# A change to a kernel

A Trainium2 kernel in raw Bass. Each change is traced through the code before it is run; then its result is given, and at the end why.

## The kernel

This version passes the check below. Parts that the changes do not touch are left out, as marked.

~~~python
from contextlib import ExitStack
import concourse.bass as bass
from concourse import mybir
ALU = mybir.AluOpType
ACT = mybir.ActivationFunctionType
AX = mybir.AxisListType
F32 = mybir.dt.float32
BF16 = mybir.dt.bfloat16
F16 = mybir.dt.float16
I32 = mybir.dt.int32
P = 128
FP8_MAX = 448.0
FP8_EPS = 1e-12
EPS = 1e-5
EPS_ACT = 1e-5
EPS_W = 1e-8
Q_MAX = 127.0
ROUND = float(2**23 + 0x6600)
HALF_OFF = 1536.0
EXP_BITS = 0x7F800000
MANT_HALF = 0x00400000
UP = float(2**20)
LEAST = 1.5 * 2.0**14
def gated_fp8_bitnet(nc, x, ctx, mask, g_x, g_f, w1, b1, w2, b2, out):
    B, S, D = x.shape
    F = w1.shape[0]
    J = S // P
    KD = D // P
    KF = F // P
    T = B * J
# ... lines 31 to 36 stand in the diff
    ctx_rows = ctx.rearrange("b (k p) n -> b p k n", p=P)
    w1_rows = w1.rearrange("(c p) d -> p c d", p=P)
    w2_rows = w2.rearrange("(c p) f -> p c f", p=P)
    with ExitStack() as es:
        def sb(name, shape, dt=F32):
            return es.enter_context(nc.sbuf_tensor(name, shape, dt))
        def pb(name, shape, dt=F32):
            return es.enter_context(nc.psum_tensor(name, shape, dt))
        def sem(name):
            return es.enter_context(nc.semaphore(name))
        x_sb = sb("x_sb", [P, B, J, D])
        ctx_sb = sb("ctx_sb", [P, B, KD, D])
        w1_sb = sb("w1_sb", [P, KF, D])
# ... lines 50 to 56 stand in the diff
        nident_b = sb("nident_b", [P, P], BF16)
        ident_h = sb("ident_h", [P, P], F16)
        ones_f = sb("ones_f", [P, P])
        minus_half = sb("minus_half", [P, J])
        off_col = sb("off_col", [P, 1])
# ... lines 62 to 67 left out
        xn = sb("xn", [P, B, J, D])
        part_max = sb("part_max", [P, 2, B])
        part_max2 = sb("part_max2", [P, 2])
        amax2 = sb("amax2", [2, 1])
        amax_diag = sb("amax_diag", [2, 2])
# ... lines 73 to 79 stand in the diff
        w_abs = sb("w_abs", [P, 2, 2])
        w_scale = sb("w_scale", [P, 2])
        w_sum = sb("w_sum", [P, 2])
# ... lines 83 to 90 stand in the diff
        w2T = sb("w2T", [P, KF, D], BF16)
        b2_gate = sb("b2_gate", [P, D])
        mask_gate = sb("mask_gate", [P, B, D])
        v = sb("v", [P, 2, 2, J * D])
        v_exp = sb("v_exp", [P, 2, J * D])
        v_big = sb("v_big", [P, 2, J * D])
        nq = sb("nq", [P, 2, B, J, D], BF16)
        xT = sb("xT", [P, 2, J, KD, P], BF16)
        xm = sb("xm", [P, B, J, D])
        x1 = sb("x1", [P, B, J, D])
        x1b = sb("x1b", [P, B, J, D])
        s_stats = sb("s_stats", [P, B, J, 6])
        s_mv = sb("s_mv", [P, B, J, 2])
        s_ve = sb("s_ve", [P, B, J])
        s_rr = sb("s_rr", [P, B, J])
        s_ac = sb("s_ac", [P, B, J])
        s_an = sb("s_an", [P, B, J])
        s_am = sb("s_am", [P, B, J])
        s_inv = sb("s_inv", [P, B, J])
# ... lines 110 to 119 stand in the diff
        hqT = sb("hqT", [P, 2, KF, P], BF16)
        h_sum = sb("h_sum", [P, T])
        h_nm = sb("h_nm", [P, T])
        h_sq = sb("h_sq", [P, T])
        h_ve = sb("h_ve", [P, T])
        h_rr = sb("h_rr", [P, T])
        h_ac = sb("h_ac", [P, T])
        h_am = sb("h_am", [P, T])
        h_inv = sb("h_inv", [P, T])
        h_a = sb("h_a", [P, T])
        h_f = sb("h_f", [P, T])
        y = sb("y", [P, B, J, D])
        p_h = [pb(f"p_h{n}", [P, NH, NB]) for n in range(2)]
        p_hT = pb("p_hT", [P, KF, P], F16)
# ... lines 134 to 140 stand in the diff
        w2_in = [sem(f"w2_in{n}") for n in range(2)]
# ... lines 142 to 147 stand in the diff
        ident_done = sem("ident_done")
        half_done = sem("half_done")
        ident_copies = sem("ident_copies")
        tanh_done = sem("tanh_done")
# ... lines 152 to 155 left out
        xn_done = sem("xn_done")
        part_done = sem("part_done")
        part2_done = sem("part2_done")
        amaxT_done = sem("amaxT_done")
        amax2_done = sem("amax2_done")
        diag_done = sem("diag_done")
        amaxB_done = sem("amaxB_done")
        amax_done = sem("amax_done")
        fscale_done = sem("fscale_done")
        coef_done = sem("coef_done")
        w_abs_done = sem("w_abs_done")
        w_sumB_done = sem("w_sumB_done")
        w_small = sem("w_small")
        w_thr_done = sem("w_thr_done")
        w_tern = sem("w_tern")
        wT_psum = sem("wT_psum")
        wT_done = sem("wT_done")
        mask_gated = sem("mask_gated")
        b2_gated = sem("b2_gated")
        v_done = sem("v_done")
        v_up = sem("v_up")
        v_exp_done = sem("v_exp_done")
        v_big_done = sem("v_big_done")
        nq_done = sem("nq_done")
# ... lines 180 to 186 left out
        s_mv_done = sem("s_mv_done")
        s_ve_done = sem("s_ve_done")
        s_rr_done = sem("s_rr_done")
        x1c_done = sem("x1c_done")
        s_ac_done = sem("s_ac_done")
        s_an_done = sem("s_an_done")
        s_am_done = sem("s_am_done")
        s_inv_done = sem("s_inv_done")
# ... lines 195 to 200 stand in the diff
        uT_psum = sem("uT_psum")
        uT_done = sem("uT_done")
        h_psum = sem("h_psum")
# ... lines 204 to 206 left out
        h_sq_done = sem("h_sq_done")
# ... lines 208 to 218 left out
        y_done = sem("y_done")
        block = es.enter_context(nc.Block())
        @block.sync
        def _(sp):
            for b in range(B):
                sp.dma_start(x_sb[:, b], x_rows[b]).then_inc(x_in[b], 16)
            for b in range(B):
                sp.dma_start(ctx_sb[:, b], ctx_rows[b]).then_inc(ctx_in[b], 16)
            for n in range(2):
                c = KF // 2
# ... lines 229 to 238 stand in the diff
            pool.memset(minus_half[:, :], -0.5).then_inc(half_done, 1)
            pool.memset(off_col[:, :], -HALF_OFF).then_inc(half_done, 1)
            pool.memset(ones_f[:, :], 1.0).then_inc(half_done, 1)
# ... lines 242 to 249 stand in the diff
                pool.wait_ge(x_small, 3 * b + 1)
# ... lines 251 to 261 stand in the diff
                    pool.tensor_tensor(xm[:, b, j], x_sb[:, b, j], mask_gate[:, b], ALU.add).then_inc(xm_done, 1)
            def norm_rows(b):
                pool.wait_ge(s_mv_done, J * (b + 1))
                pool.tensor_scalar(s_ve[:, b], s_mv[:, b, :, 1], 1.0 + EPS, EPS * EPS, ALU.mult, ALU.add)\
# ... lines 266 to 271 stand in the diff
                for j in range(J):
                    pool.tensor_tensor(x1b[:, b, j], x1[:, b, j], b2_gate[:, :], ALU.add).then_inc(x1b_done, 1)
            def hidden_rows(t):
                pool.wait_ge(h_sq_done, t + 1)
                pool.tensor_scalar(h_ve[:, t:t + 1], h_sq[:, t:t + 1], 1.0 / F, EPS, ALU.mult, ALU.add)\
# ... lines 277 to 280 left out
            def hidden_round(t):
                pool.wait_ge(h_a_done, t + 1)
                if t >= 2:
# ... lines 284 to 321 stand in the diff
                    k = m * W_TURNS + n
                    act.wait_ge(wT_psum, k + 1)
                    if m == 0:
                        dst = w1T[:, n // NH, (n % NH) * NB:(n % NH + 1) * NB]
# ... lines 326 to 350 stand in the diff
                    act.wait_ge(hc_done, t - 1)
# ... lines 352 to 365 stand in the diff
                if t >= 2:
                    act.wait_ge(y_psum, t - 1)
# ... lines 368 to 392 stand in the diff
            dve.wait_ge(ident_done, 1)
# ... lines 394 to 449 stand in the diff
                dve.wait_ge(xm_done, J * (b + 1))
                V.scalar_tensor_tensor(out=x1[:, b].rearrange("p j d -> p (j d)"),
                                       in0=p_A[:, :, :].rearrange("p j d -> p (j d)"), scalar=coef[:, 0:1],
                                       in1=xm[:, b].rearrange("p j d -> p (j d)"),
                                       op0=ALU.mult, op1=ALU.add).then_inc(x1_done, 1)
                dve.wait_ge(x1_done, b + 1)
                for j in range(J):
                    V.bn_stats(s_stats[:, b, j], x1[:, b, j]).then_inc(s_stats_done, 1)
# ... lines 458 to 467 stand in the diff
                dve.wait_ge(s_ac_done, b + 1)
                dve.wait_ge(s_rr_done, b + 1)
                V.tensor_tensor(s_an[:, b], s_ac[:, b], s_rr[:, b], ALU.mult).then_inc(s_an_done, 1)
                dve.wait_ge(s_an_done, b + 1)
# ... lines 472 to 497 stand in the diff
                    dve.wait_ge(hq_done, t - 1)
                V.tensor_scalar(hc[:, t % 2], h[:, t % 2], h_nm[:, t:t + 1], None, ALU.add).then_inc(hc_done, 1)
                dve.wait_ge(hc_done, t + 1)
                V.tensor_reduce(h_ac[:, t:t + 1], hc[:, t % 2], AX.X, ALU.max, apply_absolute_value=True)\
                    .then_inc(h_ac_done, 1)
            def hidden_scale(t):
                dve.wait_ge(h_ac_done, t + 1)
                dve.wait_ge(h_rr_done, t + 1)
                V.tensor_scalar(h_am[:, t:t + 1], h_ac[:, t:t + 1], h_rr[:, t:t + 1], EPS_ACT, ALU.mult, ALU.max)\
                    .then_inc(h_am_done, 1)
                dve.wait_ge(h_am_done, t + 1)
                V.reciprocal(h_inv[:, t:t + 1], h_am[:, t:t + 1]).then_inc(h_inv_done, 1)
                V.tensor_scalar(h_f[:, t:t + 1], h_am[:, t:t + 1], w2_gate[:, 0:1], None, ALU.mult).then_inc(h_f_done, 1)
                dve.wait_ge(h_inv_done, t + 1)
                V.tensor_scalar(h_a[:, t:t + 1], h_inv[:, t:t + 1], Q_MAX, h_rr[:, t:t + 1], ALU.mult, ALU.mult)\
                    .then_inc(h_a_done, 1)
            def second_residual(t):
                b, j = t // J, t % J
                dve.wait_ge(y_psum, t + 1)
                dve.wait_ge(h_f_done, t + 1)
# ... lines 518 to 553 stand in the diff
            M = nc.tensor
            pe.wait_ge(ident_done, 1)
            pe.wait_ge(part2_done, 1)
            M.transpose(p_A[0:2, 0, 0:P], part_max2[:, :], ident_f[:, :]).then_inc(amaxT_done, 1)
# ... lines 558 to 573 stand in the diff
                            at = c * D + kd * P
# ... lines 575 to 586 stand in the diff
                pT = p_T[:, 0:J * KD * P // 2].bitcast(BF16).rearrange("p (j k s) -> p j k s", j=J, k=KD)
                for j in range(J):
                    for k in range(KD):
                        mm = M.transpose(pT[:, j, k], nq[:, 0, b, j, k * P:(k + 1) * P], ident_b[:, :])
                mm.then_inc(xT_psum, 1)
                pe.wait_ge(xT_done, b + 1)
                if b >= 1:
                    pe.wait_ge(x1_done, b)
                else:
                    pe.wait_ge(amax_done, 1)
                for j in range(J):
                    for k in range(KD):
                        mm = M.matmul(p_A[:, j], xT[:, b % 2, j, k], nq[:, 1, b, k], start=(k == 0), stop=(k == KD - 1))
                mm.then_inc(a_psum, 1)
            def second_in(b):
                pe.wait_ge(x1q_done, J * (b + 1))
                pT = p_T[:, 0:J * KD * P // 2].bitcast(F16).rearrange("p (j k s) -> p j k s", j=J, k=KD)
                low = x1q[:, :, :].bitcast(F16).rearrange("p j (d e) -> p j d e", e=2)
                for j in range(J):
# ... lines 606 to 615 stand in the diff
                pe.wait_ge(uT_done, b + 1)
                pe.wait_ge(x1qT_done, b + 1)
                if t >= 2:
# ... lines 619 to 628 stand in the diff
                if t >= 1:
                    pe.wait_ge(hT_done, t)
                low = hq[:, t % 2].bitcast(F16).rearrange("p (f e) -> p f e", e=2)
                for c in range(KF):
                    mm = M.transpose(p_hT[:, c], low[:, c * P:(c + 1) * P, 0], ident_h[:, :])
                mm.then_inc(hT_psum, 1)
            def out_product(t):
                pe.wait_ge(hT_done, t + 1)
                if t >= 1:
                    pe.wait_ge(y_done, t)
# ... lines 639 to 664 stand in the diff
    import numpy as _np
# ... lines 666 to 681 left out
~~~

## The check

Each version is built for the chip and then run in the instruction-level simulator with its race detector on. The run must end, and the outputs must be finite and agree with the reference within bounds. A version can fail by a data race, a semaphore race, a deadlock, NaN or inf, wrong values, a read of memory that it has not written, or a refusal by the build. The simulator fills memory that was never written with NaN and refuses most reads of bytes that still belong to an earlier tile. The race detector takes semaphore waits and drains, with what follows from them, as order. Queue order serves between TensorE's matmuls and transposes, except in the row-tile case below; on another engine it does not order a compute instruction's write after an earlier compute instruction's read, whatever the distance. It also counts as data races, when nothing orders them, two engines on one PSUM bank and 32-partition quadrant, reads included; two matmuls from different row tiles of one tiling mode into one bank and quadrant; and two Pool instructions in which different Q7 cores both read or both write the same 16 partitions, the cores being counted from each operand's start partition. A wait on an engine's compute instruction covers its earlier compute instructions. Most reads of SBUF or PSUM bytes last written under another tensor's name are refused, padding included.

## Change 1, to the kernel above

~~~diff
--- before.py
+++ after.py
@@ -31,6 +31,9 @@
     NB = 512
     NH = F // NB
     W_BLOCKS = NB // P
+    PARTS = 3
+    PAIRS = PARTS * PARTS
+    FP = F // P
     W_TURNS = KF * KD // W_BLOCKS
     x_rows = x.rearrange("b (p j) d -> b p j d", j=J)
     out_rows = out.rearrange("b (p j) d -> b p j d", j=J)
@@ -50,7 +53,10 @@
         w2_sb = sb("w2_sb", [P, KD, F])
         mask_sb = sb("mask_sb", [P, B, D])
         gates = sb("gates", [P, 2])
-        b1_row = sb("b1_row", [1, F])
+        b1_sb = sb("b1_sb", [P, FP])
+        b1_rest = sb("b1_rest", [P, PARTS - 1, FP])
+        b1_parts = sb("b1_parts", [P, PARTS, FP], BF16)
+        b1_rows = sb("b1_rows", [PAIRS, F], BF16)
         b2_sb = sb("b2_sb", [P, D])
         ident_f = sb("ident_f", [P, P])
         ident_b = sb("ident_b", [P, P], BF16)
@@ -73,7 +79,6 @@
         amax = sb("amax", [P, 2])
         amax_inv = sb("amax_inv", [P, 2])
         fscale = sb("fscale", [P, 2])
-        fscale_up = sb("fscale_up", [P, 2])
         tanh_g = sb("tanh_g", [P, 2])
         amax_prod = sb("amax_prod", [P, 1])
         coef = sb("coef", [P, 1])
@@ -83,8 +88,9 @@
         w_thr = sb("w_thr", [P, 2])
         w_nthr = sb("w_nthr", [P, 2])
         w_127 = sb("w_127", [P, 2])
+        w1_scale = sb("w1_scale", [P, 1])
         w2_gate = sb("w2_gate", [P, 1])
-        junk = sb("junk", [P, F], BF16)
+        junk = sb("junk", [P, 4, F], BF16)
         w_pos = sb("w_pos", [P, 2, KF * D], BF16)
         w_neg = sb("w_neg", [P, 2, KF * D], BF16)
         w1T = sb("w1T", [P, KD, F], BF16)
@@ -110,10 +116,12 @@
         s_a = sb("s_a", [P, B, J])
         s_f = sb("s_f", [P, B, J])
         s_u = sb("s_u", [P, B, J])
+        s_rest = sb("s_rest", [P, PARTS - 1, J])
+        u_parts = sb("u_parts", [P, J, PARTS, PARTS], BF16)
         x1c = sb("x1c", [P, J, D])
         x1q = sb("x1q", [P, J, D])
         x1qT = sb("x1qT", [P, 2, J, KD, P], BF16)
-        uT = sb("uT", [1, 2, J, P])
+        uT = sb("uT", [PAIRS, 2, J, P], BF16)
         h = sb("h", [P, 2, F])
         hc = sb("hc", [P, 2, F])
         hq = sb("hq", [P, 2, F])
@@ -134,7 +142,8 @@
         p_T = pb("p_T", [P, NB])
         p_A = pb("p_A", [P, J, D])
         p_y = pb("p_y", [P, NB])
-        p_w = [p_h[n // NH][:, n % NH, :] for n in range(2 * NH)]
+        banks = [p_h[n // NH][:, n % NH, :] for n in range(2 * NH)]
+        p_w = [banks, banks[NH:]]
         x_in = [sem(f"x_in{b}") for b in range(B)]
         ctx_in = [sem(f"ctx_in{b}") for b in range(B)]
         w1_in = [sem(f"w1_in{n}") for n in range(2)]
@@ -142,6 +151,9 @@
         gates_in = sem("gates_in")
         mask_in = sem("mask_in")
         b1_in = sem("b1_in")
+        b1_split = sem("b1_split")
+        b1_ready = sem("b1_ready")
+        b1_rows_in = sem("b1_rows_in")
         b2_in = sem("b2_in")
         out_done = sem("out_done")
         c_pool = sem("c_pool")
@@ -195,6 +207,8 @@
         s_a_done = sem("s_a_done")
         s_f_done = sem("s_f_done")
         s_u_done = sem("s_u_done")
+        u_split = sem("u_split")
+        u_ready = sem("u_ready")
         x1q_done = sem("x1q_done")
         x1qT_psum = sem("x1qT_psum")
         x1qT_done = sem("x1qT_done")
@@ -229,10 +243,15 @@
                 sp.dma_start(w1_sb[:, n * c:(n + 1) * c], w1_rows[:, n * c:(n + 1) * c]).then_inc(w1_in[n], 16)
             for n in range(2):
                 sp.dma_start(w2_sb[:, n:n + 1], w2_rows[:, n:n + 1]).then_inc(w2_in[n], 16)
-            for b in range(B):
-                sp.wait_ge(y_done, J * (b + 1))
-                sp.dma_start(out_rows[b], y[:, b]).then_inc(out_done, 16)
-            sp.wait_ge(out_done, 16 * B)
+            sp.wait_ge(b1_ready, PARTS)
+            for m in range(PARTS):
+                for r in range(PARTS):
+                    sp.dma_start(b1_rows[PARTS * r + m:PARTS * r + m + 1, :].rearrange("o (p c) -> o p c", c=FP),
+                                 b1_parts[:, m, :]).then_inc(b1_rows_in, 16)
+            for t in range(T):
+                sp.wait_ge(y_done, t + 1)
+                sp.dma_start(out_rows[t // J, :, t % J], y[:, t // J, t % J]).then_inc(out_done, 16)
+            sp.wait_ge(out_done, 16 * T)
         @block.gpsimd
         def _(pool):
             pool.memset(ident_f[:, :], 0.0).then_inc(c_pool, 1)
@@ -242,8 +261,7 @@
             pool.wait_ge(c_pool, 1)
             pool.affine_select(out=ident_f[:, :], in_=ident_f[:, :], compare_op=ALU.not_equal, fill=1.0,
                                base=0, pattern=[[-1, P]], channel_multiplier=1).then_inc(ident_done, 1)
-            pool.wait_ge(half_done, 1)
-            for b in range(B):
+            def x_rows_scale(b):
                 pool.wait_ge(x_mv_done, J * (b + 1))
                 pool.tensor_scalar(x_ve[:, b], x_mv[:, b, :, 1], EPS, None, ALU.add).then_inc(x_small, 1)
                 pool.tensor_scalar(x_nm[:, b], x_mv[:, b, :, 0], -1.0, None, ALU.mult).then_inc(x_small, 1)
@@ -251,11 +269,25 @@
                 pool.tensor_tensor(x_rstd[:, b], x_ve[:, b], minus_half[:, :], ALU.pow).then_inc(x_small, 1)
                 pool.wait_ge(x_small, 3 * b + 3)
                 pool.tensor_tensor(x_nb[:, b], x_nm[:, b], x_rstd[:, b], ALU.mult).then_inc(x_nb_done, 1)
-            pool.wait_ge(tanh_done, 1)
-            pool.wait_ge(mask_in, 16)
-            pool.tensor_scalar(mask_gate[:, :, :], mask_sb[:, :, :], tanh_g[:, 0:1], None, ALU.mult).then_inc(mask_gated, 1)
-            pool.wait_ge(b2_in, 16)
-            pool.tensor_scalar(b2_gate[:, :], b2_sb[:, :], tanh_g[:, 1:2], None, ALU.mult).then_inc(b2_gated, 1)
+            def bias_parts():
+                pool.wait_ge(b1_in, 16)
+                pool.tensor_copy(b1_parts[:, 0], b1_sb[:, :]).then_inc(b1_ready, 1)
+                pool.wait_ge(b1_ready, 1)
+                pool.tensor_tensor(b1_rest[:, 0], b1_sb[:, :], b1_parts[:, 0], ALU.subtract).then_inc(b1_split, 1)
+                pool.wait_ge(b1_split, 1)
+                pool.tensor_copy(b1_parts[:, 1], b1_rest[:, 0]).then_inc(b1_ready, 1)
+                pool.wait_ge(b1_ready, 2)
+                pool.tensor_tensor(b1_rest[:, 1], b1_rest[:, 0], b1_parts[:, 1], ALU.subtract).then_inc(b1_split, 1)
+                pool.wait_ge(b1_split, 2)
+                pool.tensor_copy(b1_parts[:, 2], b1_rest[:, 1]).then_inc(b1_ready, 1)
+            def scaled_up(b, m):
+                src = (xn, ctx_sb)[m]
+                pool.wait_ge(fscale_done, 1)
+                pool.wait_ge(xn_done, J * (b + 1))
+                if b >= 1:
+                    pool.wait_ge(nq_done, 2 * b + m - 1)
+                pool.tensor_scalar(v_exp[:, m], src[:, b].rearrange("p j d -> p (j d)"), fscale[:, m:m + 1], UP,
+                                   ALU.mult, ALU.mult).then_inc(v_up, 1)
             def residual_in(b):
                 pool.wait_ge(mask_gated, 1)
                 for j in range(J):
@@ -266,6 +298,29 @@
                     .then_inc(s_ve_done, 1)
                 pool.wait_ge(s_ve_done, b + 1)
                 pool.tensor_tensor(s_rr[:, b], s_ve[:, b], minus_half[:, :], ALU.pow).then_inc(s_rr_done, 1)
+            def norm_round(b):
+                pool.wait_ge(s_a_done, b + 1)
+                pool.wait_ge(x1c_done, J * (b + 1))
+                if b >= 1:
+                    pool.wait_ge(x1qT_psum, b)
+                for j in range(J):
+                    pool.tensor_scalar(x1q[:, j], x1c[:, j], s_a[:, b, j:j + 1], ROUND, ALU.mult, ALU.add)\
+                        .then_inc(x1q_done, 1)
+            def scale_parts(b):
+                def three(a):
+                    return a.rearrange("p (j o) -> p j o", o=1).broadcast_to([P, J, PARTS])
+                pool.wait_ge(s_u_done, b + 1)
+                if b >= 1:
+                    pool.wait_ge(uT_psum, b)
+                pool.tensor_copy(u_parts[:, :, 0], three(s_u[:, b])).then_inc(u_split, 1)
+                pool.wait_ge(u_split, 4 * b + 1)
+                pool.tensor_tensor(s_rest[:, 0], s_u[:, b], u_parts[:, :, 0, 0], ALU.subtract).then_inc(u_split, 1)
+                pool.wait_ge(u_split, 4 * b + 2)
+                pool.tensor_copy(u_parts[:, :, 1], three(s_rest[:, 0])).then_inc(u_split, 1)
+                pool.wait_ge(u_split, 4 * b + 3)
+                pool.tensor_tensor(s_rest[:, 1], s_rest[:, 0], u_parts[:, :, 1, 0], ALU.subtract).then_inc(u_split, 1)
+                pool.wait_ge(u_split, 4 * b + 4)
+                pool.tensor_copy(u_parts[:, :, 2], three(s_rest[:, 1])).then_inc(u_ready, 1)
             def residual_out(b):
                 pool.wait_ge(x1_done, b + 1)
                 pool.wait_ge(b2_gated, 1)
@@ -284,38 +339,63 @@
                     pool.wait_ge(hT_psum, t - 1)
                 pool.tensor_scalar(hq[:, t % 2], hc[:, t % 2], h_a[:, t:t + 1], ROUND, ALU.mult, ALU.add)\
                     .then_inc(hq_done, 1)
+            pool.wait_ge(half_done, 1)
             for b in range(B):
+                x_rows_scale(b)
+            bias_parts()
+            pool.wait_ge(tanh_done, 1)
+            pool.wait_ge(mask_in, 16)
+            pool.tensor_scalar(mask_gate[:, :, :], mask_sb[:, :, :], tanh_g[:, 0:1], 1.0, ALU.mult, ALU.mult)\
+                .then_inc(mask_gated, 1)
+            residual_in(0)
+            scaled_up(0, 0)
+            scaled_up(0, 1)
+            pool.wait_ge(b2_in, 16)
+            pool.tensor_scalar(b2_gate[:, :], b2_sb[:, :], tanh_g[:, 1:2], 1.0, ALU.mult, ALU.mult).then_inc(b2_gated, 1)
+            scaled_up(1, 0)
+            scaled_up(1, 1)
+            norm_rows(0)
+            norm_round(0)
+            scale_parts(0)
+            for b in range(1, B):
                 residual_in(b)
-            norm_rows(0)
             residual_out(0)
             for t in range(T):
+                b = t // J + 1
                 hidden_rows(t)
+                if t % J == 0 and b < B:
+                    norm_rows(b)
                 hidden_round(t)
-                if t % J == 0 and t // J + 1 < B:
-                    norm_rows(t // J + 1)
-                    residual_out(t // J + 1)
+                if t % J == 0 and b < B:
+                    norm_round(b)
+                    scale_parts(b)
+                if t % J == 0 and b + 1 < B:
+                    scaled_up(b + 1, 0)
+                    scaled_up(b + 1, 1)
+                if t % J == J - 1 and b < B:
+                    residual_out(b)
         @block.scalar
         def _(act):
             act.dma_start(gates[:, 0:1], g_x.partition_broadcast(P)).then_inc(gates_in, 16)
             act.dma_start(gates[:, 1:2], g_f.partition_broadcast(P)).then_inc(gates_in, 16)
+            act.dma_start(b1_sb[:, :], b1.rearrange("(p c) -> p c", c=FP)).then_inc(b1_in, 16)
             act.dma_start(mask_sb[:, :, :], mask.rearrange("b o n -> (o b) n").partition_broadcast(P)).then_inc(mask_in, 16)
-            act.dma_start(b1_row[:, :], b1.rearrange("(o f) -> o f", o=1)).then_inc(b1_in, 16)
             act.dma_start(b2_sb[:, :], b2.partition_broadcast(P)).then_inc(b2_in, 16)
             act.wait_ge(gates_in, 32)
             nc.scalar.activation(tanh_g[:, :], gates[:, :], ACT.Tanh).then_inc(tanh_done, 1)
-            for b in range(B):
+            nc.scalar.preload_act_table(ACT.Gelu)
+            def normed(b):
                 act.wait_ge(x_nb_done, b + 1)
                 act.wait_ge(x_small, 3 * b + 3)
                 for j in range(J):
                     nc.scalar.activation(xn[:, b, j], x_sb[:, b, j], ACT.Identity, bias=x_nb[:, b, j:j + 1],
                                          scale=x_rstd[:, b, j:j + 1]).then_inc(xn_done, 1)
-            for m, (w, w_in) in enumerate(((w1_sb, w1_in), (w2_sb, w2_in))):
+            def abs_sums(m):
+                w, w_in = ((w1_sb, w1_in), (w2_sb, w2_in))[m]
                 flat = w[:, :, :].rearrange("p c n -> p (c n)")
                 for n in range(2):
                     act.wait_ge(w_in[n], 16)
-                    if m + n:
-                        act.wait_ge(w_abs_done, 2 * m + n)
-                    nc.scalar.activation(junk[:, :], flat[:, n * F:(n + 1) * F], ACT.Abs,
+                    nc.scalar.activation(junk[:, 2 * m + n], flat[:, n * F:(n + 1) * F], ACT.Abs,
                                          accum_out=w_abs[:, m, n:n + 1]).then_inc(w_abs_done, 1)
             def weights_out(m):
                 for n in range(W_TURNS):
@@ -326,25 +406,38 @@
                     else:
                         c = W_BLOCKS // KD
                         dst = w2T[:, n * c:(n + 1) * c, :].rearrange("p c n -> p (c n)")
-                    nc.scalar.activation(dst, p_w[k % len(p_w)], ACT.Copy).then_inc(wT_done, 1)
-            def scaled(b):
+                    nc.scalar.activation(dst, p_w[m][n % len(p_w[m])], ACT.Copy).then_inc(wT_done, 1)
+            def scaled(b, m):
+                src = (xn, ctx_sb)[m]
                 act.wait_ge(fscale_done, 1)
-                for m, src in ((0, xn), (1, ctx_sb)):
-                    k = 2 * b + m
-                    if b >= 2:
-                        act.wait_ge(v_big_done, k - 3)
-                    nc.scalar.activation(v[:, b % 2, m], src[:, b].rearrange("p j d -> p (j d)"), ACT.Copy,
-                                         scale=fscale[:, m:m + 1]).then_inc(v_done, 1)
+                if b >= 2:
+                    act.wait_ge(v_big_done, 2 * (b - 2) + m + 1)
+                nc.scalar.activation(v[:, b % 2, m], src[:, b].rearrange("p j d -> p (j d)"), ACT.Copy,
+                                     scale=fscale[:, m:m + 1]).then_inc(v_done, 1)
             def xT_out(b):
                 act.wait_ge(xT_psum, b + 1)
                 if b >= 2:
                     act.wait_ge(a_psum, b - 1)
                 nc.scalar.activation(xT[:, b % 2].rearrange("p j k s -> p (j k s)"),
                                      p_T[:, 0:J * KD * P // 2].bitcast(BF16), ACT.Copy).then_inc(xT_done, 1)
-            def uT_out(b):
+            def centred(b):
+                act.wait_ge(s_mv_done, J * (b + 1))
+                if b >= 1:
+                    act.wait_ge(x1q_done, J * b)
+                for j in range(J):
+                    nc.scalar.activation(x1c[:, j], x1[:, b, j], ACT.Identity, bias=s_mv[:, b, j, 0:1], scale=-1.0)\
+                        .then_inc(x1c_done, 1)
+            def norm_T_out(b):
+                act.wait_ge(x1qT_psum, b + 1)
+                if b >= 2:
+                    act.wait_ge(h_psum, J * (b - 1))
+                nc.scalar.activation(x1qT[:, b % 2].rearrange("p j k s -> p (j k s)"),
+                                     p_T[:, 0:J * KD * P // 2].bitcast(F16), ACT.Identity,
+                                     bias=off_col[:, 0:1]).then_inc(x1qT_done, 1)
                 act.wait_ge(uT_psum, b + 1)
-                nc.scalar.activation(uT[0:1, b % 2].rearrange("p j s -> p (j s)"), p_T[0:1, NB // 2:NB // 2 + J * P],
-                                     ACT.Copy).then_inc(uT_done, 1)
+                nc.scalar.activation(uT[:, b % 2].rearrange("p j s -> p (j s)"),
+                                     p_T[0:PAIRS, NB // 2:NB // 2 + J * P // 2].bitcast(BF16), ACT.Copy)\
+                    .then_inc(uT_done, 1)
             def gelu(t):
                 act.wait_ge(h_psum, t + 1)
                 if t >= 2:
@@ -352,14 +445,13 @@
                 nc.scalar.activation(h[:, t % 2], p_h[t % 2][:, :, :].rearrange("p a n -> p (a n)"), ACT.Gelu,
                                      scale=s_f[:, t // J, t % J:t % J + 1],
                                      accum_out=h_sum[:, t:t + 1]).then_inc(h_done, 1)
-            def centre(t):
                 act.wait_ge(h_done, t + 1)
                 nc.scalar.mul(h_nm[:, t:t + 1], h_sum[:, t:t + 1], -1.0 / F).then_inc(h_nm_done, 1)
             def squares(t):
                 act.wait_ge(h_nm_done, t + 1)
-                if t >= 1:
-                    act.wait_ge(h_sq_done, t)
-                nc.scalar.activation(junk[:, :], h[:, t % 2], ACT.Square, bias=h_nm[:, t:t + 1],
+                if t >= 2:
+                    act.wait_ge(h_sq_done, t - 1)
+                nc.scalar.activation(junk[:, t % 2], h[:, t % 2], ACT.Square, bias=h_nm[:, t:t + 1],
                                      accum_out=h_sq[:, t:t + 1]).then_inc(h_sq_done, 1)
             def hT_out(t):
                 act.wait_ge(hT_psum, t + 1)
@@ -368,25 +460,41 @@
                 nc.scalar.activation(hqT[:, t % 2].rearrange("p c s -> p (c s)"),
                                      p_hT[:, :, :].rearrange("p c s -> p (c s)"), ACT.Identity,
                                      bias=off_col[:, 0:1]).then_inc(hT_done, 1)
+            for b in range(B):
+                normed(b)
+            abs_sums(0)
+            scaled(0, 0)
+            scaled(0, 1)
+            abs_sums(1)
             act.wait_ge(half_done, 2)
-            scaled(0)
+            xT_out(0)
             weights_out(0)
-            xT_out(0)
-            weights_out(1)
-            scaled(1)
-            uT_out(0)
+            centred(0)
+            scaled(1, 0)
+            scaled(1, 1)
+            norm_T_out(0)
             for t in range(T):
+                b = t // J + 1
                 gelu(t)
-                centre(t)
-                squares(t)
-                b = t // J + 1
-                if t % J == 0 and b < B:
-                    xT_out(b)
+                if t % J == 0:
+                    if b < B:
+                        xT_out(b)
+                    squares(t)
+                    if t >= 1:
+                        hT_out(t - 1)
+                    else:
+                        weights_out(1)
+                    if b < B:
+                        centred(b)
                     if b + 1 < B:
-                        scaled(b + 1)
-                hT_out(t)
-                if t % J == 0 and b < B:
-                    uT_out(b)
+                        scaled(b + 1, 0)
+                        scaled(b + 1, 1)
+                else:
+                    squares(t)
+                    if b < B:
+                        norm_T_out(b)
+                    hT_out(t - 1)
+            hT_out(T - 1)
         @block.vector
         def _(dve):
             V = nc.vector
@@ -394,56 +502,74 @@
             V.tensor_copy(ident_b[:, :], ident_f[:, :]).then_inc(ident_copies, 1)
             V.tensor_copy(ident_h[:, :], ident_f[:, :]).then_inc(ident_copies, 1)
             V.tensor_scalar(nident_b[:, :], ident_f[:, :], -1.0, None, ALU.mult).then_inc(ident_copies, 1)
-            for b in range(B):
+            def x_moments(b):
                 dve.wait_ge(x_in[b], 16)
                 for j in range(J):
                     V.bn_stats(x_stats[:, b, j], x_sb[:, b, j]).then_inc(x_stats_done, 1)
                 for j in range(J):
                     dve.wait_ge(x_stats_done, J * b + j + 1)
                     V.bn_aggr(x_mv[:, b, j], x_stats[:, b, j]).then_inc(x_mv_done, 1)
-            for b in range(B):
+            def x_largest(b):
                 dve.wait_ge(xn_done, J * (b + 1))
                 V.tensor_reduce(part_max[:, 0, b:b + 1], xn[:, b], AX.XY, ALU.max,
                                 apply_absolute_value=True).then_inc(part_done, 1)
+            def ctx_largest(b):
                 dve.wait_ge(ctx_in[b], 16)
                 V.tensor_reduce(part_max[:, 1, b:b + 1], ctx_sb[:, b], AX.XY, ALU.max,
                                 apply_absolute_value=True).then_inc(part_done, 1)
-            dve.wait_ge(part_done, 2 * B)
-            V.tensor_reduce(part_max2[:, :], part_max[:, :, :], AX.X, ALU.max).then_inc(part2_done, 1)
-            dve.wait_ge(amaxT_done, 1)
-            V.tensor_reduce(amax2[:, :], p_A[0:2, 0, 0:P], AX.X, ALU.max).then_inc(amax2_done, 1)
-            dve.wait_ge(amax2_done, 1)
-            V.tensor_scalar(amax_diag[:, :], ident_f[0:2, 0:2], amax2[:, 0:1], None, ALU.mult).then_inc(diag_done, 1)
-            dve.wait_ge(amaxB_done, 1)
-            V.tensor_scalar(amax[:, :], p_A[:, 0, 0:2], FP8_EPS, None, ALU.max).then_inc(amax_done, 1)
-            dve.wait_ge(amax_done, 1)
-            V.reciprocal(amax_inv[:, :], amax[:, :]).then_inc(amax_done, 1)
-            dve.wait_ge(amax_done, 2)
-            V.tensor_scalar(fscale[:, :], amax_inv[:, :], FP8_MAX, None, ALU.mult).then_inc(fscale_done, 1)
-            V.tensor_scalar(fscale_up[:, :], amax_inv[:, :], FP8_MAX, UP, ALU.mult, ALU.mult).then_inc(fscale_done, 1)
-            V.tensor_tensor(amax_prod[:, :], amax[:, 0:1], amax[:, 1:2], ALU.mult).then_inc(amax_done, 1)
-            dve.wait_ge(amax_done, 3)
-            dve.wait_ge(tanh_done, 1)
-            V.scalar_tensor_tensor(out=coef[:, :], in0=amax_prod[:, :], scalar=1.0 / (FP8_MAX * FP8_MAX),
-                                   in1=tanh_g[:, 0:1], op0=ALU.mult, op1=ALU.mult).then_inc(coef_done, 1)
-            def fp8(b):
-                for m, src in ((0, xn), (1, ctx_sb)):
-                    k = 2 * b + m
-                    dve.wait_ge(fscale_done, 2)
-                    V.tensor_scalar(v_exp[:, m], src[:, b].rearrange("p j d -> p (j d)"), fscale_up[:, m:m + 1],
-                                    None, ALU.mult).then_inc(v_up, 1)
-                    dve.wait_ge(v_up, k + 1)
-                    bits = v_exp[:, m].bitcast(I32)
-                    V.tensor_scalar(bits, bits, EXP_BITS, MANT_HALF, ALU.bitwise_and, ALU.bitwise_or)\
-                        .then_inc(v_exp_done, 1)
-                    dve.wait_ge(v_exp_done, k + 1)
-                    dve.wait_ge(v_done, k + 1)
-                    V.scalar_tensor_tensor(out=v_big[:, m], in0=v_exp[:, m], scalar=LEAST, in1=v[:, b % 2, m],
-                                           op0=ALU.max, op1=ALU.add).then_inc(v_big_done, 1)
-                    dve.wait_ge(v_big_done, k + 1)
-                    V.scalar_tensor_tensor(out=nq[:, m, b].rearrange("p j d -> p (j d)"), in0=v_exp[:, m],
-                                           scalar=LEAST, in1=v_big[:, m],
-                                           op0=ALU.max, op1=ALU.subtract).then_inc(nq_done, 1)
+            def fp8_scales():
+                dve.wait_ge(part_done, 2 * B)
+                V.tensor_reduce(part_max2[:, :], part_max[:, :, :], AX.X, ALU.max).then_inc(part2_done, 1)
+                dve.wait_ge(amaxT_done, 1)
+                V.tensor_reduce(amax2[:, :], p_A[0:2, 0, 0:P], AX.X, ALU.max).then_inc(amax2_done, 1)
+                dve.wait_ge(amax2_done, 1)
+                V.tensor_scalar(amax_diag[:, :], ident_f[0:2, 0:2], amax2[:, 0:1], None, ALU.mult).then_inc(diag_done, 1)
+                dve.wait_ge(amaxB_done, 1)
+                V.tensor_scalar(amax[:, :], p_A[:, 0, 0:2], FP8_EPS, None, ALU.max).then_inc(amax_done, 1)
+                dve.wait_ge(amax_done, 1)
+                V.reciprocal(amax_inv[:, :], amax[:, :]).then_inc(amax_done, 1)
+                dve.wait_ge(amax_done, 2)
+                V.tensor_scalar(fscale[:, :], amax_inv[:, :], FP8_MAX, None, ALU.mult).then_inc(fscale_done, 1)
+                V.tensor_tensor(amax_prod[:, :], amax[:, 0:1], amax[:, 1:2], ALU.mult).then_inc(amax_done, 1)
+                dve.wait_ge(amax_done, 3)
+                dve.wait_ge(tanh_done, 1)
+                V.scalar_tensor_tensor(out=coef[:, :], in0=amax_prod[:, :], scalar=1.0 / (FP8_MAX * FP8_MAX),
+                                       in1=tanh_g[:, 0:1], op0=ALU.mult, op1=ALU.mult).then_inc(coef_done, 1)
+            def fp8(b, m):
+                k = 2 * b + m
+                dve.wait_ge(v_up, k + 1)
+                bits = v_exp[:, m].bitcast(I32)
+                V.tensor_scalar(bits, bits, EXP_BITS, MANT_HALF, ALU.bitwise_and, ALU.bitwise_or)\
+                    .then_inc(v_exp_done, 1)
+                dve.wait_ge(v_exp_done, k + 1)
+                dve.wait_ge(v_done, k + 1)
+                V.scalar_tensor_tensor(out=v_big[:, m], in0=v_exp[:, m], scalar=LEAST, in1=v[:, b % 2, m],
+                                       op0=ALU.max, op1=ALU.add).then_inc(v_big_done, 1)
+                dve.wait_ge(v_big_done, k + 1)
+                V.scalar_tensor_tensor(out=nq[:, m, b].rearrange("p j d -> p (j d)"), in0=v_exp[:, m],
+                                       scalar=LEAST, in1=v_big[:, m],
+                                       op0=ALU.max, op1=ALU.subtract).then_inc(nq_done, 1)
+            def weight_scales(m):
+                k = 5 * m
+                dve.wait_ge(w_sumB_done, m + 1)
+                V.tensor_reduce(w_sum[:, m:m + 1], p_y[:, 2 * m:2 * m + 2], AX.X, ALU.add).then_inc(w_small, 1)
+                dve.wait_ge(w_small, k + 1)
+                V.tensor_scalar(w_scale[:, m:m + 1], w_sum[:, m:m + 1], 1.0 / (F * D), EPS_W, ALU.mult, ALU.max)\
+                    .then_inc(w_small, 1)
+                dve.wait_ge(w_small, k + 2)
+                V.tensor_scalar(w_thr[:, m:m + 1], w_scale[:, m:m + 1], 0.5, None, ALU.mult).then_inc(w_small, 1)
+                V.tensor_scalar(w_nthr[:, m:m + 1], w_scale[:, m:m + 1], -0.5, None, ALU.mult).then_inc(w_small, 1)
+                V.tensor_scalar(w_127[:, m:m + 1], w_scale[:, m:m + 1], 1.0 / Q_MAX, None, ALU.mult).then_inc(w_thr_done, 1)
+                dve.wait_ge(w_thr_done, m + 1)
+                if m == 1:
+                    V.tensor_scalar(w2_gate[:, :], w_127[:, 1:2], tanh_g[:, 1:2], None, ALU.mult).then_inc(w_small, 1)
+                else:
+                    V.tensor_copy(w1_scale[:, :], w_127[:, 0:1]).then_inc(w_small, 1)
+                dve.wait_ge(w_small, k + 4)
+            def ternary(m):
+                flat = (w1_sb, w2_sb)[m][:, :, :].rearrange("p c n -> p (c n)")
+                V.tensor_scalar(w_pos[:, m], flat, w_thr[:, m:m + 1], None, ALU.is_gt).then_inc(w_tern, 1)
+                V.tensor_scalar(w_neg[:, m], flat, w_nthr[:, m:m + 1], None, ALU.is_lt).then_inc(w_tern, 1)
             def first_residual(b):
                 dve.wait_ge(a_psum, b + 1)
                 dve.wait_ge(coef_done, 1)
@@ -458,10 +584,7 @@
                 for j in range(J):
                     dve.wait_ge(s_stats_done, J * b + j + 1)
                     V.bn_aggr(s_mv[:, b, j], s_stats[:, b, j]).then_inc(s_mv_done, 1)
-                for j in range(J):
-                    dve.wait_ge(s_mv_done, J * b + j + 1)
-                    V.tensor_scalar(x1c[:, j], x1[:, b, j], s_mv[:, b, j, 0:1], None, ALU.subtract)\
-                        .then_inc(x1c_done, 1)
+            def norm_scale(b):
                 dve.wait_ge(x1c_done, J * (b + 1))
                 V.tensor_reduce(s_ac[:, b], x1c[:, :, :], AX.X, ALU.max, apply_absolute_value=True)\
                     .then_inc(s_ac_done, 1)
@@ -472,26 +595,12 @@
                 V.tensor_scalar(s_am[:, b], s_an[:, b], EPS_ACT, None, ALU.max).then_inc(s_am_done, 1)
                 dve.wait_ge(s_am_done, b + 1)
                 V.reciprocal(s_inv[:, b], s_am[:, b]).then_inc(s_inv_done, 1)
-                dve.wait_ge(w_thr_done, 1)
                 V.tensor_scalar(s_f[:, b], s_am[:, b], w_127[:, 0:1], None, ALU.mult).then_inc(s_f_done, 1)
                 dve.wait_ge(s_inv_done, b + 1)
-                V.scalar_tensor_tensor(out=s_a[:, b], in0=s_inv[:, b], scalar=Q_MAX, in1=s_rr[:, b],
+                V.scalar_tensor_tensor(out=s_a[:, b], in0=s_inv[:, b], scalar=-Q_MAX, in1=s_rr[:, b],
                                        op0=ALU.mult, op1=ALU.mult).then_inc(s_a_done, 1)
                 dve.wait_ge(s_f_done, b + 1)
                 V.reciprocal(s_u[:, b], s_f[:, b]).then_inc(s_u_done, 1)
-                dve.wait_ge(s_a_done, b + 1)
-                if b >= 1:
-                    dve.wait_ge(x1qT_psum, b)
-                for j in range(J):
-                    V.tensor_scalar(x1q[:, j], x1c[:, j], s_a[:, b, j:j + 1], ROUND, ALU.mult, ALU.add)\
-                        .then_inc(x1q_done, 1)
-            def x1qT_out(b):
-                dve.wait_ge(x1qT_psum, b + 1)
-                if b >= 2:
-                    dve.wait_ge(h_psum, J * (b - 1))
-                V.tensor_scalar(x1qT[:, b % 2].rearrange("p j k s -> p (j k s)"),
-                                p_T[:, 0:J * KD * P // 2].bitcast(F16), -HALF_OFF, None, ALU.add)\
-                    .then_inc(x1qT_done, 1)
             def hidden(t):
                 dve.wait_ge(h_nm_done, t + 1)
                 if t >= 2:
@@ -518,36 +627,46 @@
                 dve.wait_ge(x1b_done, t + 1)
                 V.scalar_tensor_tensor(out=y[:, b, j], in0=p_y[:, 0:D], scalar=h_f[:, t:t + 1], in1=x1b[:, b, j],
                                        op0=ALU.mult, op1=ALU.add).then_inc(y_done, 1)
-            fp8(0)
-            dve.wait_ge(w_sumB_done, 1)
-            V.tensor_reduce(w_sum[:, :], p_y[:, 0:4].rearrange("p (m n) -> p m n", n=2), AX.X, ALU.add).then_inc(w_small, 1)
-            dve.wait_ge(w_small, 1)
-            V.tensor_scalar(w_scale[:, :], w_sum[:, :], 1.0 / (F * D), EPS_W, ALU.mult, ALU.max).then_inc(w_small, 1)
-            dve.wait_ge(w_small, 2)
-            V.tensor_scalar(w_thr[:, :], w_scale[:, :], 0.5, None, ALU.mult).then_inc(w_small, 1)
-            V.tensor_scalar(w_nthr[:, :], w_scale[:, :], -0.5, None, ALU.mult).then_inc(w_small, 1)
-            V.tensor_scalar(w_127[:, :], w_scale[:, :], 1.0 / Q_MAX, None, ALU.mult).then_inc(w_thr_done, 1)
-            dve.wait_ge(w_thr_done, 1)
-            V.tensor_scalar(w2_gate[:, :], w_127[:, 1:2], tanh_g[:, 1:2], None, ALU.mult).then_inc(w_small, 1)
-            dve.wait_ge(w_small, 5)
-            for m, w in enumerate((w1_sb, w2_sb)):
-                flat = w[:, :, :].rearrange("p c n -> p (c n)")
-                V.tensor_scalar(w_pos[:, m], flat, w_thr[:, m:m + 1], None, ALU.is_gt).then_inc(w_tern, 1)
-                V.tensor_scalar(w_neg[:, m], flat, w_nthr[:, m:m + 1], None, ALU.is_lt).then_inc(w_tern, 1)
+            x_moments(0)
+            x_moments(1)
+            x_moments(2)
+            x_largest(0)
+            x_moments(3)
+            x_largest(1)
+            ctx_largest(0)
+            ctx_largest(1)
+            x_largest(2)
+            ctx_largest(2)
+            ctx_largest(3)
+            x_largest(3)
+            fp8_scales()
+            weight_scales(0)
+            fp8(0, 0)
+            fp8(0, 1)
+            ternary(0)
+            weight_scales(1)
             first_residual(0)
-            x1qT_out(0)
-            fp8(1)
+            norm_scale(0)
+            ternary(1)
+            fp8(1, 0)
+            fp8(1, 1)
             for t in range(T):
+                b = t // J + 1
                 hidden(t)
-                b = t // J + 1
+                if t % J == 0:
+                    if b < B:
+                        first_residual(b)
+                    hidden_scale(t)
+                    if b < B:
+                        norm_scale(b)
+                else:
+                    if b + 1 < B:
+                        fp8(b + 1, 0)
+                    hidden_scale(t)
+                    if b + 1 < B:
+                        fp8(b + 1, 1)
                 if t >= 1:
                     second_residual(t - 1)
-                hidden_scale(t)
-                if t % J == 0 and b + 1 < B:
-                    fp8(b + 1)
-                if t % J == 0 and b < B:
-                    first_residual(b)
-                    x1qT_out(b)
             second_residual(T - 1)
         @block.tensor
         def _(pe):
@@ -558,16 +677,21 @@
             pe.wait_ge(half_done, 3)
             pe.wait_ge(diag_done, 1)
             M.matmul(p_A[:, 0, 0:2], ones_f[0:2, :], amax_diag[:, :], start=True, stop=True).then_inc(amaxB_done, 1)
-            pe.wait_ge(w_abs_done, 4)
-            M.matmul(p_y[:, 0:4], ones_f[:, :], w_abs[:, :, :].rearrange("p m n -> p (m n)"),
-                     start=True, stop=True).then_inc(w_sumB_done, 1)
-            pe.wait_ge(ident_copies, 3)
+            def weight_sums(m):
+                pe.wait_ge(w_abs_done, 2 * (m + 1))
+                if m == 1:
+                    pe.wait_ge(w_small, 1)
+                M.matmul(p_y[:, 2 * m:2 * m + 2], ones_f[:, :], w_abs[:, m], start=True, stop=True)\
+                    .then_inc(w_sumB_done, 1)
             def weights(m):
+                pe.wait_ge(ident_copies, 3)
                 pe.wait_ge(w_tern, 2 * m + 2)
+                if m == 1:
+                    pe.wait_ge(wT_done, W_TURNS)
                 for n in range(W_TURNS):
                     k = m * W_TURNS + n
-                    if k >= len(p_w):
-                        pe.wait_ge(wT_done, k - len(p_w) + 1)
+                    if n >= len(p_w[m]):
+                        pe.wait_ge(wT_done, k - len(p_w[m]) + 1)
                     for i in range(W_BLOCKS):
                         if m == 0:
                             kd, c = n // NH, (n % NH) * W_BLOCKS + i
@@ -575,12 +699,13 @@
                         else:
                             c, kd = n * W_BLOCKS // KD + i // KD, i % KD
                             at = kd * F + c * P
-                        dst = p_w[k % len(p_w)][:, i * P:(i + 1) * P]
+                        dst = p_w[m][n % len(p_w[m])][:, i * P:(i + 1) * P]
                         M.matmul(dst, w_pos[:, m, at:at + P], ident_b[:, :], start=True, stop=False)
                         mm = M.matmul(dst, w_neg[:, m, at:at + P], nident_b[:, :], start=False, stop=True)
                     mm.then_inc(wT_psum, 1)
             def first_product(b):
                 pe.wait_ge(nq_done, 2 * b + 2)
+                pe.wait_ge(ident_copies, 3)
                 if b >= 1:
                     pe.wait_ge(x1qT_done, b)
                     pe.wait_ge(uT_done, b)
@@ -606,10 +731,11 @@
                     for k in range(KD):
                         mm = M.transpose(pT[:, j, k], low[:, j, k * P:(k + 1) * P, 0], ident_h[:, :])
                 mm.then_inc(x1qT_psum, 1)
-                pe.wait_ge(s_u_done, b + 1)
+                pe.wait_ge(u_ready, b + 1)
                 pe.wait_ge(x1qT_done, b + 1)
-                for j in range(J):
-                    mm = M.transpose(p_T[0:1, NB // 2 + j * P:NB // 2 + (j + 1) * P], s_u[:, b, j:j + 1], ident_f[:, :])
+                uP = p_T[0:PAIRS, NB // 2:NB // 2 + J * P // 2].bitcast(BF16).rearrange("p (j s) -> p j s", j=J)
+                for j in range(J):
+                    mm = M.transpose(uP[:, j], u_parts[:, j].rearrange("p r m -> p (r m)"), ident_b[:, :])
                 mm.then_inc(uT_psum, 1)
             def hidden_product(t):
                 b, j = t // J, t % J
@@ -619,10 +745,9 @@
                     pe.wait_ge(h_done, t - 1)
                 for n in range(NH):
                     cols = slice(n * NB, (n + 1) * NB)
-                    M.matmul(p_h[t % 2][:, n], uT[0:1, b % 2, j], b1_row[0:1, cols], start=True, stop=False)
                     for k in range(KD):
-                        mm = M.matmul(p_h[t % 2][:, n], x1qT[:, b % 2, j, k], w1T[:, k, cols],
-                                      start=False, stop=(k == KD - 1))
+                        M.matmul(p_h[t % 2][:, n], x1qT[:, b % 2, j, k], w1T[:, k, cols], start=(k == 0), stop=False)
+                    mm = M.matmul(p_h[t % 2][:, n], uT[:, b % 2, j], b1_rows[:, cols], start=False, stop=True)
                 mm.then_inc(h_psum, 1)
             def hidden_T(t):
                 pe.wait_ge(hq_done, t + 1)
@@ -639,26 +764,35 @@
                 for c in range(KF):
                     mm = M.matmul(p_y[:, 0:D], hqT[:, t % 2, c], w2T[:, c], start=(c == 0), stop=(c == KF - 1))
                 mm.then_inc(y_psum, 1)
+            weight_sums(0)
+            first_product(0)
             weights(0)
-            first_product(0)
+            weight_sums(1)
+            second_in(0)
+            pe.wait_ge(wT_done, W_TURNS)
+            pe.wait_ge(b1_rows_in, 16 * PAIRS)
+            hidden_product(0)
             weights(1)
-            second_in(0)
-            pe.wait_ge(wT_done, 2 * W_TURNS)
-            pe.wait_ge(b1_in, 16)
-            hidden_product(0)
-            hidden_product(1)
             for t in range(T):
                 b = t // J + 1
-                if t % J == 0 and b < B:
-                    first_product(b)
-                if t % J == J - 1 and b < B:
+                if t % J == 0:
+                    if b < B:
+                        first_product(b)
+                    if t >= 1:
+                        hidden_T(t - 1)
+                    else:
+                        pe.wait_ge(wT_done, 2 * W_TURNS)
                     hidden_product(t + 1)
-                hidden_T(t)
-                out_product(t)
-                if t % J == 0 and b < B:
-                    second_in(b)
-                if t % J == J - 1 and b < B:
-                    hidden_product(t + 2)
+                    if t >= 1:
+                        out_product(t - 1)
+                else:
+                    hidden_T(t - 1)
+                    if b < B:
+                        second_in(b)
+                        hidden_product(t + 1)
+                    out_product(t - 1)
+            hidden_T(T - 1)
+            out_product(T - 1)
 _INS = ['x', 'ctx_2048', 'mask_Bx1xS2_ff0', 'g_xattn', 'g_ffn', 'L0_ffn_w1', 'L0_ffn_b1', 'L0_ffn_w2', 'L0_ffn_b2']
 _OUTS = [((4, 256, 256), 'float32')]
 def kernel(**inputs):
~~~

### Trace

1. The hunks in diff order.
- Constants: PARTS = 3, PAIRS = 9, FP = F // P.
- Bias buffers: b1_row gives way to b1_sb, b1_rest, b1_parts and b1_rows [9, F] BF16.
- fscale_up is dropped; w1_scale is added; junk gets 4 slots; s_rest and u_parts are added; uT becomes [9, 2, J, P] BF16.
- p_w becomes `[banks, banks[NH:]]`.
- Semaphores b1_split, b1_ready, b1_rows_in, u_split and u_ready are added.
- SP: nine DMAs into b1_rows; output is stored per t.
- Pool: takes over the v_exp scaling, the x1q rounding and the splitting of s_u and b1; new order.
- ACT: takes over centring and the x1qT evacuation; new order, with `weights_out(1)` inside the t loop.
- DVE: weight scales are per m, with w_small in steps of 5; new order.
- PE: weight sums are per m; `weights(1)` is placed after `hidden_product(0)`; the bias matmul comes last in its group; new loop.

2. Sizes. The output is (4, 256, 256), so B = 4, S = 256, D = 256, J = 2, KD = 2, T = 8. F is not printed directly, but `flat[:, n * F:(n + 1) * F]` for n = 0, 1 over KF * D = 2F elements fits any F. W_BLOCKS = 512 / 128 = 4, W_TURNS = (F/128) * 2 / 4 = F/256, and NH = F/512, so W_TURNS = 2 * NH for every F. PSUM holds 2 * NH banks of p_h plus at least four others, so NH is at most 2. F = 1024 gives NH = 2, KF = 8, W_TURNS = 4.

3. Bias as nine products: do the rows pair up? `u_parts[:, :, r]` is s_u's part r repeated over m, and `p r m -> p (r m)` puts it at row 3r + m. SP writes `b1_parts[:, m, :]` to row `PARTS * r + m`. Element p * 8 + c of a row matches `b1.rearrange("(p c) -> p c", c=FP)`. The sum covers all nine pairs. b1_rows_in reaches 9 * 16 = 144, which PE waits for in full. The DMA shapes [1, 128, 8] and [128, 8] differ by a unit dim; the Trainium skill does not say that this is refused.

4. Splits on Pool: u_split rises four times per b and the waits are 4b + 1 to 4b + 4. Reuse of u_parts and s_rest is held by `pool.wait_ge(uT_psum, b)`, whose transposes waited for u_ready. This closes.

5. Sign of x1q: `centred` writes mean − x1, and `scalar=-Q_MAX` negates s_a, so the product is unchanged; s_ac takes absolute values. x1c is rewritten only after `act.wait_ge(x1q_done, J * b)`, and x1q itself waited on s_a_done, which follows the DVE reduce over x1c. Closed.

6. v_exp: Pool rewrites slot m after `pool.wait_ge(nq_done, 2 * b + m - 1)`. For b = 1 this is 1 and 2, which are fp8(0, 0) and fp8(0, 1). The v_big rewrite follows v_up, hence that same nq_done. ctx_sb is reached through fscale_done, after DVE waited for ctx_in. Closed.

7. w_small: reduce 1, scale 2, thr 3, nthr 4, w1_scale or w2_gate 5. The last wait, k + 4, covers both thresholds. w2_gate, count 10, is not awaited itself, but DVE later waits on x1_done from its own later instruction, which covers it. p_y: weight_sums(1) waits for w_small 1, DVE's read. Closed.

8. Order at the start. PE: weight_sums(0), first_product(0), weights(0), weight_sums(1), second_in(0). weights(0) uses `p_w[0]`, all 2 * NH = 4 banks, for 4 turns, so it needs no evacuation. DVE reaches first_residual(0) once w_sumB_done is 2 and a_psum is 1. ACT does xT_out(0), weights_out(0), centred(0), scaled(1, 0), scaled(1, 1), norm_T_out(0). Pool does norm_rows(0), norm_round(0), scale_parts(0). Each wait here has a producer ahead of it, so hidden_product(0) runs with wT_done = 4, and ACT's gelu(0) follows at h_psum = 1.

9. weights(1) on PE. Its list is `banks[NH:]`, which has NH = 2 entries, against W_TURNS = 4 turns. The lines are `if n >= len(p_w[m]):` and `pe.wait_ge(wT_done, k - len(p_w[m]) + 1)`. Turn n = 0 is k = 4, n = 1 is k = 5, and wT_psum reaches 6. Turn n = 2 is k = 6 and waits for wT_done >= 6 − 2 + 1 = 5. Only four increments exist so far, all from weights_out(0). Who supplies the fifth?

10. The fifth comes from ACT's `weights_out(1)`. In the loop at t = 0 ACT runs `gelu(0)`, then, since b = 1 < 4, `xT_out(1)`, then `squares(0)`, and only then the `else: weights_out(1)` branch. xT_out(1) opens with `act.wait_ge(xT_psum, b + 1)`, that is xT_psum >= 2.

11. xT_psum is raised only by first_product. first_product(0) gave 1. first_product(1) is PE's first call inside `for t in range(T)`, after `weights(1)` in program text. Could PE get there early? Waits sit on PE's stream in order, and the only reordering that the Trainium skill's TensorE page grants is LDWEIGHTS pulled ahead of in-flight matmuls; matmuls and transposes stay in program order. So first_product(1) stands behind the wait for wT_done >= 5.

12. The cycle: PE waits in weights(1), turn 2, for an ACT copy; ACT waits in xT_out(1) for a PE transpose that is placed after weights(1). Does any other engine raise wT_done or xT_psum? The printed increments are only `.then_inc(wT_done, 1)` in weights_out and `mm.then_inc(xT_psum, 1)` in first_product. Does another F escape? With NH = 1, W_TURNS = 2, the list has one bank, and turn n = 1 (k = 3) waits for wT_done 3, above the 2 given by weights_out(0). It is the same cycle.

13. Remaining places. `out_rows[t // J, :, t % J]` matches y's [P, D]. Out_done totals 16 * 8. SBUF grows by about 3 KiB on roughly 176 KiB, below 208 KiB. The BF16 uT transpose fills 128 fp32 columns of p_T from column 256, within the bank; PE writes it after x1qT_done, so ACT's read of that bank is finished. No earlier fault appears in these.

14. Forecast: the scale and bias paths close, while the wait of step 9 and that of step 10 hold each other on every schedule, independent of timing and data. The run should stop with PE in weights(1) and ACT in xT_out(1), before any output row is stored: a deadlock.

Verdict before the run: it deadlocks (chance of passing: 2 in 100).

### Result

The version deadlocked.

~~~text
DeadlockException: Deadlock detected!
simulate(): machine quiescent with 49 timeline(s) still parked — deadlock:
  core 0 I-1011: parked on SemWait { wait: SyncWait { sync_type: semaphore, id: 145, ant_name: Some("wT_done"), wait_mode: sem_ge_imm, wait_value: Some(5), wait_reg: None }, receive_overhead_ns: 29 }
  core 0 I-194: parked on SemWait {
~~~

## Trying a fix

Steps 9 to 12 found this fault. The message's `wT_done` wait for 5, on core 0 I-1011, is PE's at k = 6 in `weights(1)`. The I-194 entry is cut; the cycle puts ACT in `xT_out(1)`. ACT must copy these turns before that call.

~~~diff
--- before.py
+++ after.py
@@ -477,4 +477,6 @@
                 b = t // J + 1
                 gelu(t)
+                if t == 0:
+                    weights_out(1)
                 if t % J == 0:
                     if b < B:
@@ -483,6 +485,4 @@
                     if t >= 1:
                         hT_out(t - 1)
-                    else:
-                        weights_out(1)
                     if b < B:
                         centred(b)
~~~

`weights_out(1)` now needs only `wT_psum` 5 to 8; its copies release turns k = 6 and 7, then PE reaches `first_product(1)` and `xT_out(1)` can pass. `ternary(1)` precedes DVE's loop, so no new cycle appears. `gelu(0)` reads `p_h[0]` while `weights(1)` writes `p_h[1]`, and `hidden_product(1)` waits for `wT_done` 8. No count or buffer changes. The remaining risk is a fault in the long new schedule that the deadlock hid. Chance of passing: 88 in 100.

The patched version passed the check.

The pass confirms that the wait for the fifth `wT_done` is met and that no hidden fault stopped the run; nothing was run on a chip. The patch cures the cycle and keeps the two-bank list and ACT's copies inside the loop. `xT_out(1)` needs the later `first_product(1)` anyway. The printed code shows no second place to mend.

## Why change 1 failed

The deciding rule comes from the code's waits and the Trainium skill's TensorE page: matmuls stay in program order and only LDWEIGHTS is pulled ahead. Before the change, ACT ran `weights_out(1)` ahead of its loop, with nothing from `first_product(1)` in front of it. A chip would hang as well (not run), since an unsatisfiable set of semaphore waits hangs hardware.

The trace in hindsight. Steps 9 to 12 decided it, and they hold in the run. Recounted: k = 6 gives 6 − 2 + 1 = 5; b1_rows_in reaches 9 × 16 = 144; the printed buffers grow by 3,264 bytes per partition, so "about 3 KiB" holds. The wait value 5 also fits F = 1024 from step 2, where NH = 1 would have given 3. Step 3 left open whether the build takes the bias DMA shapes: the run reached the simulator, so it does, and the patched version passed with them. The trace named no second fault, and the patched version showed none.

To carry over. When a ring has fewer slots than turns and a change moves its evacuation later in the evacuating engine's stream, list every wait that engine meets before the evacuation that the ring's blocking wait needs. Check that none of them depends, directly or through other engines, on an instruction placed after that blocking wait.
